# A change to a kernel

A Trainium2 kernel in raw Bass. Each change is traced through the code before it is run; then its result is given, and at the end why.

## The inputs

The reference program's inputs, by name, type and shape:

~~~text
x: float32 [16, 256, 256]
ctx_768: float32 [16, 120, 192]
mask_BxS_bf1: bool [16, 256]
mask_BxS2_bf1: bool [16, 120]
L0_xattn_Wq: float32 [256, 512]
L0_xattn_Wk: float32 [192, 512]
L0_xattn_Wv: float32 [192, 512]
L0_xattn_Wo: float32 [512, 256]
L0_xattn_bo: float32 [256]
L0_ffn_weight: float32 [256, 256]
L0_ffn_bias: float32 [256]
L1_xattn_w_q: float32 [256, 256]
L1_xattn_b_q: float32 [256]
L1_xattn_w_k: float32 [192, 256]
L1_xattn_b_k: float32 [256]
L1_xattn_w_v: float32 [192, 256]
L1_xattn_b_v: float32 [256]
L1_xattn_w_o: float32 [256, 256]
L1_xattn_b_o: float32 [256]
L1_ffn_gate_w: float32 [16, 256]
L1_ffn_expert_w: float32 [16, 256, 256]
L1_ffn_expert_b: float32 [16, 256]
L2_xattn_Wq: float32 [256, 1024]
L2_xattn_Wk: float32 [192, 1024]
L2_xattn_Wv: float32 [192, 1024]
L2_xattn_Wout: float32 [1024, 256]
L2_xattn_bout: float32 [256]
L2_ffn_ternary_weight: int32 [256, 256]
L2_ffn_bias: float32 [256]
L2_ffn_act_scale: float32 []
L3_xattn_Wq: float32 [256, 128]
L3_xattn_Wk: float32 [192, 128]
L3_xattn_Wv: float32 [192, 256]
L3_xattn_W_film_in: float32 [256, 512]
L3_xattn_b_film_in: float32 [512]
L3_xattn_W_film_out: float32 [256, 512]
L3_xattn_b_film_out: float32 [512]
L3_xattn_g_norm_in: float32 [256]
L3_xattn_b_norm_in: float32 [256]
L3_xattn_g_norm_out: float32 [256]
L3_xattn_b_norm_out: float32 [256]
L3_xattn_g_ffn: float32 [256]
L3_xattn_b_ffn: float32 [256]
L3_xattn_W1: float32 [256, 1024]
L3_xattn_b1: float32 [1024]
L3_xattn_W2: float32 [1024, 256]
L3_xattn_b2: float32 [256]
L3_xattn_log_dt: float32 [256]
L3_xattn_A_re: float32 [256, 64]
L3_xattn_A_im: float32 [256, 64]
L3_xattn_C_re: float32 [256, 64]
L3_xattn_C_im: float32 [256, 64]
L3_xattn_D_skip: float32 [256]
L3_xattn_mod_gate: float32 []
L3_ffn_Wr: float32 [8, 256]
L3_ffn_Wqkv: float32 [8, 256, 384]
L3_ffn_Wo: float32 [8, 128, 256]
~~~

## The kernel

This version passes the check below. Parts that the changes do not touch are left out, as marked.

~~~python
from contextlib import ExitStack
import numpy as np
import concourse.bass as bass
# ... lines 4 to 9 stand in the diff
ALU = mybir.AluOpType
ACT = mybir.ActivationFunctionType
AX = mybir.AxisListType
P = 128
B, S, D = 16, 256, 256
NCTX, DC = 120, 192
LANES = S // P
TILES = B * LANES
DK = D // P
CP = DC // 2
LN_EPS = 1e-5
ROUND = 1.5 * 2.0 ** 23
class Counter:
    def __init__(self, sem):
        self.sem, self.base = sem, 0
    def count(self, n):
        return self.base + n + 1
class Chain:
    def __init__(self, eng, sem):
        self.eng, self.sem, self.n = eng, sem, 0
    def restart(self):
        if self.n:
            self.eng.sem_clear(self.sem)
        self.n = 0
    def restart_always(self):
        self.eng.sem_clear(self.sem)
        self.n = 0
    def link(self, instruction):
        self.n += 1
        instruction.then_inc(self.sem, 1)
        self.eng.wait_ge(self.sem, self.n)
# ... lines 41 to 48 left out
class Whole:
    def __init__(self, nc, io, ctx):
        self.nc, self.io = nc, io
        self.x_res = ctx.enter_context(nc.sbuf_tensor("x_res", [P, TILES + 1, D], F32))
        self.ident = ctx.enter_context(nc.sbuf_tensor("ident", [P, P], F32))
        self.ident16 = ctx.enter_context(nc.sbuf_tensor("ident16", [P, P], BF16))
        self.ones = ctx.enter_context(nc.sbuf_tensor("ones", [P, P], F32))
# ... lines 56 to 58 left out
        self.mean_var = ctx.enter_context(nc.sbuf_tensor("mean_var", [P, LANES, 2], F32))
# ... lines 60 to 68 left out
    def lane(self, s):
        return self.psum[:, 4 * s:4 * s + 4, :]
    def advance(self, **events):
        for name, n in events.items():
            self.counters[name].base += n
LOOKED_BACK = ("x_updated", "kv_ready", "exped", "attn_ready", "gated_used", "prob_t_psum", "prob_t_ready",
               "prob_t_ready2", "film_out_ready", "xn_kept", "xn_t_psum", "gather_psum", "gather_kept", "rope_kept")
def load_x(nc, w):
    loaded = w.counter("inputs_loaded")
    for name in LOOKED_BACK:
        w.counter(name).base = 1
    with nc.Block() as block:
        @block.sync
        def _(sp):
# ... lines 83 to 85 left out
            step = TILES // 4
            for c in range(4):
                sp.dma_start(w.x_res[:, c * step:(c + 1) * step, :],
                             x_tiles[:, c * step:(c + 1) * step, :]).then_inc(loaded.sem, 16)
            sp.dma_start(w.ident[:, :], w.io["ident"]).then_inc(loaded.sem, 16)
            sp.wait_ge(loaded.sem, 16 * 5)
        @block.vector
        def _(dve):
            dve.memset(w.ones[:, :], 1.0)
            dve.memset(w.x_res[:, TILES, :], 0.0)
# ... lines 96 to 98 left out
            dve.tensor_copy(w.ident16[:, :], w.ident[:, :])
    loaded.base += 16 * 5
def store_x(nc, w, out):
    stored = w.counter("output_stored")
    with nc.Block() as block:
        @block.sync
        def _(sp):
            out_tiles = out.rearrange("b (l p) d -> p (b l) d", p=P)
            step = TILES // 4
            for c in range(4):
                sp.dma_start(out_tiles[:, c * step:(c + 1) * step, :],
                             w.x_res[:, c * step:(c + 1) * step, :]).then_inc(stored.sem, 16)
            sp.wait_ge(stored.sem, 16 * 4)
def layernorm_stats(dve, w, chain, u, s):
    chain.link(dve.bn_stats(w.stats[:, s, :], w.x_res[:, u, :]))
    dve.bn_aggr(w.mean_var[:, s, :], w.stats[:, s, :]).then_inc(w.counter("stats_ready").sem, 1)
def layernorm_rstd(pool, w, chain, u, s):
    pool.wait_ge(w.counter("stats_ready").sem, w.counter("stats_ready").count(u))
    chain.link(pool.tensor_tensor(w.rstd[:, s:s + 1], w.mean_var[:, s, 1:2], w.eps[:, 0:1], ALU.add))
    pool.tensor_tensor(w.rstd[:, s:s + 1], w.rstd[:, s:s + 1], w.neg_half[:, 0:1],
                       ALU.pow).then_inc(w.counter("rstd_ready").sem, 1)
def layernorm_apply(dve, w, xn, u, s):
    dve.wait_ge(w.counter("rstd_ready").sem, w.counter("rstd_ready").count(u))
    return dve.tensor_scalar(xn, w.x_res[:, u, :], w.mean_var[:, s, 0:1], w.rstd[:, s:s + 1],
                             ALU.subtract, ALU.mult)
def transpose_tile(pe, w, xn, bank, ident):
    for k in range(DK):
        last = pe.transpose(bank[:, k * P:(k + 1) * P], xn[:, k * P:(k + 1) * P], ident)
    return last
def attention_stage(tag, heads, dim, q_w, k_w, v_w, o_w, o_b, q_b=None, k_b=None, v_b=None):
# ... lines 129 to 132 left out
    scale = float(dim) ** -0.5
    def stage(nc, w, ctx):
        io = w.io
        def sb(name, shape, dt=F32):
            return ctx.enter_context(nc.sbuf_tensor(f"{tag}_{name}", shape, dt))
# ... lines 138 to 149 left out
        xn = sb("xn", [P, LANES, D])
        xn_t = sb("xn_t", [P, LANES, DK, P])
        q_t = sb("q_t", [P, LANES, parts, P])
        top = sb("top", [P, LANES, per, parts])
        total = sb("total", [P, LANES, per, parts])
# ... lines 155 to 160 left out
        loaded = w.counter("weights_loaded")
# ... lines 162 to 187 left out
        all_loaded = loaded.base + 16 * len(loads)
        sig = w.counter
        ctx_copied, kv_ready, kv_copied = sig("ctx_copied"), sig("kv_ready"), sig("kv_copied")
        xn_ready, xn_t_psum, xn_t_ready = sig("xn_ready"), sig("xn_t_psum"), sig("xn_t_ready")
        q_psum, q_ready = sig("q_psum"), sig("q_ready")
        scores_psum, shifted, exped = sig("scores_psum"), sig("shifted"), sig("exped")
        inverse_ready, normalised = sig("inverse_ready"), sig("normalised")
# ... lines 195 to 199 left out
        with nc.allow_non_contiguous_dma(reason="padded weights"), nc.Block() as block:
# ... lines 201 to 208 left out
            def _(pool):
# ... lines 210 to 217 left out
                with pool.Fori(0, B) as i:
# ... lines 219 to 223 left out
                    for s in range(LANES):
                        u = i * LANES + s
                        pool.wait_ge(inverse_ready.sem, inverse_ready.count(u))
                        pool.tensor_tensor(
                            prob[:, s, :, :, :], prob[:, s, :, :, :],
                            total[:, s, :, :].unsqueeze(3).to_broadcast([P, per, parts, NCTX]),
                            ALU.mult).then_inc(normalised.sem, 1)
# ... lines 231 to 279 left out
            def _(act):
                act.wait_ge(loaded.sem, all_loaded)
                with act.Fori(0, B) as i:
# ... lines 283 to 294 left out
                    for s in range(LANES):
                        u = i * LANES + s
                        act.wait_ge(shifted.sem, shifted.count(u))
                        act.activation(prob[:, s, :, :, :], prob[:, s, :, :, :], ACT.Exp,
                                       scale=scale).then_inc(exped.sem, 1)
# ... lines 300 to 306 left out
            def _(pe):
                pe.wait_ge(loaded.sem, all_loaded)
                with pe.Fori(0, B) as i:
# ... lines 310 to 334 left out
                    pe.wait_ge(kv_copied.sem, kv_copied.base + 2 * i + 2)
                    for s in range(LANES):
# ... lines 337 to 342 left out
                        last.then_inc(scores_psum.sem, 1)
                    for s in range(LANES):
                        pe.wait_ge(normalised.sem, normalised.count(i * LANES + s))
# ... lines 346 to 366 left out
        loaded.base = all_loaded
        if padded:
            cleared.base += 1
        w.advance(ctx_copied=B, kv_ready=B, kv_copied=2 * B)
# ... lines 371 to 375 left out
def quantised_stage(tag, prepare):
    per_token = tag == "int8"
    def stage(nc, w, ctx):
        io = w.io
        def sb(name, shape, dt=F32):
            return ctx.enter_context(nc.sbuf_tensor(f"{tag}_{name}", shape, dt))
# ... lines 382 to 385 left out
        xn = sb("xn", [P, LANES, D])
# ... lines 387 to 392 left out
        sig = w.counter
        xn_ready, xn_t_psum, xn_t_ready = sig("xn_ready"), sig("xn_t_psum"), sig("xn_t_ready")
        out_psum, x_updated, x_biased = sig("out_psum"), sig("x_updated"), sig("x_biased")
        with nc.Block() as block:
# ... lines 397 to 409 left out
            def _(dve):
                chain = Chain(dve, w.chains["dve"])
                with dve.Fori(0, B) as i:
                    for s in range(LANES):
                        layernorm_stats(dve, w, chain, i * LANES + s, s)
                    for s in range(LANES):
# ... lines 416 to 431 left out
                        dve.tensor_scalar(x_q[:, s, :], xn[:, s, :], 127.0, None,
                                          ALU.min).then_inc(xn_ready.sem, 1)
# ... lines 434 to 449 left out
            def _(act):
                with act.Fori(0, B) as i:
                    for s in range(LANES):
                        u = i * LANES + s
                        act.wait_ge(xn_t_psum.sem, xn_t_psum.count(u))
                        act.activation(x_qt[:, s, :, :],
                                       w.lane(s)[:, 0, 0:P].bitcast(BF16).rearrange("p (k t) -> p k t", t=P),
                                       ACT.Copy).then_inc(xn_t_ready.sem, 1)
            @block.tensor
            def _(pe):
                with pe.Fori(0, B) as i:
                    for s in range(LANES):
                        pe.wait_ge(xn_ready.sem, xn_ready.count(i * LANES + s))
                        transpose_tile(pe, w, x_q[:, s, :], w.lane(s)[:, 0, 0:P].bitcast(BF16),
                                       w.ident16[:, :]).then_inc(xn_t_psum.sem, 1)
                    for s in range(LANES):
                        u = i * LANES + s
                        pe.wait_ge(xn_t_ready.sem, xn_t_ready.count(u))
                        for k in range(DK):
                            last = pe.matmul(w.lane(s)[:, 1, 0:D], x_qt[:, s, k, :], w_t[:, k, :],
                                             start=(k == 0), stop=(k == DK - 1))
                        last.then_inc(out_psum.sem, 1)
        w.advance(**{name: TILES for name in (
            "stats_ready", "rstd_ready", "xn_ready", "xn_t_psum", "xn_t_ready", "out_psum",
            "x_updated", "x_biased")})
    return stage
def prepare_int8(nc, w, sb, w_t, w_scale, bias):
    weight = sb("weight", [P, DK, D])
# ... lines 478 to 481 left out
    loaded, quantised, turned = w.counter("weights_loaded"), w.counter("w_quantised"), w.counter("w_turned")
    all_loaded = loaded.base + 32
    with nc.Block() as block:
        @block.sync
        def _(sp):
            sp.dma_start(weight[:, :, :], w.io["L0_ffn_weight"].rearrange("(m p) n -> p m n", p=P)
# ... lines 488 to 491 left out
        def _(dve):
            chain = Chain(dve, w.chains["dve"])
            dve.wait_ge(loaded.sem, all_loaded)
            chain.link(dve.tensor_reduce(amax[:, :], weight[:, :, :], AX.X, ALU.max,
                                         apply_absolute_value=True))
            chain.link(dve.tensor_scalar(amax[:, :], amax[:, :], 1e-8, 1.0 / 127.0, ALU.max, ALU.mult))
            chain.link(dve.reciprocal(inverse[:, :], amax[:, :]))
            for m in range(DK):
                chain.link(dve.tensor_scalar(weight[:, m, :], weight[:, m, :], inverse[:, m:m + 1], ROUND,
                                             ALU.mult, ALU.add))
                chain.link(dve.tensor_scalar(weight[:, m, :], weight[:, m, :], ROUND, -128.0,
                                             ALU.subtract, ALU.max))
                chain.link(dve.tensor_scalar(w_q[:, m, :], weight[:, m, :], 127.0, None, ALU.min))
                chain.link(dve.tensor_scalar(diag[:, m, :], w.ident[:, :], amax[:, m:m + 1], None, ALU.mult))
            dve.engine_nop().then_inc(quantised.sem, 1)
            dve.wait_ge(turned.sem, turned.count(0))
# ... lines 508 to 510 left out
            chain.restart()
        @block.tensor
        def _(pe):
# ... lines 514 to 519 left out
            for m in range(DK):
                last = pe.matmul(w.psum[:, 1, m * P:(m + 1) * P], w.ones[:, :], diag[:, m, :],
                                 start=True, stop=True)
            last.then_inc(turned.sem, 1)
    loaded.base = all_loaded
    w.advance(w_quantised=1, w_turned=1)
def prepare_ternary(nc, w, sb, w_t, w_scale, bias):
    weight = sb("weight", [P, DK, D], I32)
    loaded = w.counter("weights_loaded")
    all_loaded = loaded.base + 48
    with nc.Block() as block:
        @block.sync
        def _(sp):
            sp.dma_start(weight[:, :, :], w.io["ternary_t"].rearrange("(k p) n -> p k n", p=P)
                         ).then_inc(loaded.sem, 16)
            sp.dma_start(bias[:, :], w.io["L2_ffn_bias"].partition_broadcast(P)).then_inc(loaded.sem, 16)
            sp.dma_start(w_scale[:, 0:1], w.io["act_scale"].partition_broadcast(P)).then_inc(loaded.sem, 16)
            sp.wait_ge(loaded.sem, all_loaded)
        @block.vector
        def _(dve):
            chain = Chain(dve, w.chains["dve"])
            dve.wait_ge(loaded.sem, all_loaded)
            chain.link(dve.tensor_scalar(w_scale[:, 0:1], w_scale[:, 0:1], 1e-5, None, ALU.max))
            chain.link(dve.reciprocal(w_scale[:, 1:2], w_scale[:, 0:1]))
            chain.link(dve.tensor_scalar(w_t[:, :, :], weight[:, :, :], -1.0, None, ALU.add))
            chain.restart()
    loaded.base = all_loaded
EXPERTS = 16
PAIRS = EXPERTS // 2
def experts_stage(nc, w, ctx):
    io = w.io
    def sb(name, shape, dt=F32):
# ... lines 552 to 561 stand in the diff
    best = sb("best", [P, LANES, 8])
    best_at = sb("best_at", [P, LANES, 8], U32)
    at = sb("at", [P, LANES, 2])
    pick = sb("pick", [P, LANES, 2, EXPERTS])
# ... lines 566 to 699 stand in the diff
    scale = 1.5 * float(dim) ** -0.5
    chunk = 4 * NCTX
    chunks = B // 4
    TURN = 4
    NORM_AT, TURN_AT, QUERY_AT = 2, 3, 5
    io = w.io
    def sb(name, shape, dt=F32):
        return ctx.enter_context(nc.sbuf_tensor(f"global_{name}", shape, dt))
    KEYS = B * NCTX
    KT = KEYS // P
    k_t = sb("k_t", [P, heads, KEYS])
    v = sb("v", [P, KT, inner])
    sig = w.counter
    loaded, projected, copied = sig("weights_loaded"), sig("kv_ready"), sig("kv_copied")
    with ExitStack() as once, nc.Block() as block:
        wk = once.enter_context(nc.sbuf_tensor("global_wk", [CP, 2, inner], F32))
        wv = once.enter_context(nc.sbuf_tensor("global_wv", [CP, 2, inner], F32))
        ctx_t = once.enter_context(nc.sbuf_tensor("global_ctx_t", [CP, 2, KEYS], F32))
        all_loaded = loaded.base + 48
        groups = [("k", h, c) for h in range(heads) for c in range(chunks)]
        groups += [("v", t, c) for t in range(KT) for c in range(inner // 512)]
        @block.sync
        def _(sp):
            for dst, src in ((wk[:, :, :], io["L2_xattn_Wk"].rearrange("(k p) n -> p k n", p=CP)),
                             (ctx_t[:, :, :], io["ctx_t"].rearrange("(k p) b j -> p k (b j)", p=CP)),
                             (wv[:, :, :], io["L2_xattn_Wv"].rearrange("(k p) n -> p k n", p=CP))):
                sp.dma_start(dst, src).then_inc(loaded.sem, 16)
# ... lines 727 to 752 left out
        def _(act):
            for n in range(1, len(groups), 2):
                act.wait_ge(projected.sem, projected.count(n))
                act.activation(*place(n), ACT.Copy).then_inc(sig("kv_copied2").sem, 1)
    loaded.base = all_loaded
    w.advance(kv_ready=len(groups), kv_copied=(len(groups) + 1) // 2, kv_copied2=len(groups) // 2)
    wq = sb("wq", [P, DK, inner])
    wo = sb("wo", [P, heads, D])
    xn = sb("xn", [P, D])
    xn_t = sb("xn_t", [P, DK, P])
    q_t = sb("q_t", [P, heads, P])
    top = sb("top", [P, chunks])
# ... lines 765 to 770 left out
    all_loaded = loaded.base + 32
    turns = [list(range(t * TURN, min((t + 1) * TURN, KT))) for t in range(chunks)]
    xn_ready, xn_t_psum, xn_t_ready = sig("xn_ready"), sig("xn_t_psum"), sig("xn_t_ready")
    q_psum, q_ready = sig("q_psum"), sig("q_ready")
    scores_psum, bias_ready, exped = sig("scores_psum"), sig("shifted"), sig("exped")
# ... lines 776 to 778 left out
    with nc.Block() as block:
# ... lines 780 to 785 left out
        def _(pool):
            chain = Chain(pool, w.chains["pool"])
            with pool.Fori(0, TILES + 1) as u:
                chain.restart_always()
                layernorm_rstd(pool, w, chain, u, 0)
            chain.restart_always()
        @block.vector
        def _(dve):
            chain = Chain(dve, w.chains["dve"])
            dve.wait_ge(loaded.sem, all_loaded)
            def maximum(n, h):
                for c in range(chunks):
                    dve.wait_ge(scores_psum.sem, scores_psum.count(n * chunks + c))
                    ins = dve.tensor_reduce(top[:, c:c + 1], w.psum[:, c, 0:chunk], AX.X, ALU.max)
                chain.link(ins)
                chain.link(dve.tensor_reduce(bias[:, h % 2:h % 2 + 1], top[:, :], AX.X, ALU.max))
                dve.tensor_scalar(bias[:, h % 2:h % 2 + 1], bias[:, h % 2:h % 2 + 1], -scale, None,
                                  ALU.mult).then_inc(bias_ready.sem, 1)
# ... lines 804 to 809 left out
            def output(u, h):
# ... lines 811 to 816 left out
                dve.scalar_tensor_tensor(w.x_res[:, u, :], w.psum[:, 7, 0:D], inverse[:, h % 2:h % 2 + 1],
                                         w.x_res[:, u, :], ALU.mult, ALU.add).then_inc(x_updated.sem, 1)
# ... lines 819 to 822 left out
            def normalise(u):
                layernorm_stats(dve, w, chain, u, 0)
                layernorm_apply(dve, w, xn[:, :], u, 0).then_inc(xn_ready.sem, 1)
# ... lines 826 to 850 left out
        def _(act):
            act.wait_ge(loaded.sem, all_loaded)
            def exponential(n, h):
                act.wait_ge(bias_ready.sem, bias_ready.count(n))
                for c in range(chunks):
                    act.activation(prob[:, h % 2, c * chunk:(c + 1) * chunk], w.psum[:, c, 0:chunk], ACT.Exp,
                                   bias=bias[:, h % 2:h % 2 + 1], scale=scale,
                                   accum_out=part_sum[:, h % heads, c:c + 1]).then_inc(exped.sem, 1)
            def normalised(u):
                act.wait_ge(xn_t_psum.sem, xn_t_psum.count(u))
                act.activation(xn_t[:, :, :], w.psum[:, 4, 0:D].rearrange("p (k t) -> p k t", t=P),
                               ACT.Copy).then_inc(xn_t_ready.sem, 1)
            normalised(0)
            exponential(0, 0)
            with act.Fori(0, TILES) as u:
                for h in range(heads):
                    n = u * heads + h
                    act.wait_ge(prob_t_psum.sem, prob_t_psum.count(n * chunks + 1))
                    act.activation(prob_t[:, 1, :, :], w.psum[:, 5, :].rearrange("p (k t) -> p k t", t=P),
                                   ACT.Copy).then_inc(odd_ready.sem, 1)
# ... lines 871 to 874 left out
                    act.activation(attn_t[:, h % 2, :], w.psum[:, 6, 0:P], ACT.Copy).then_inc(attn_ready.sem, 1)
        @block.tensor
        def _(pe):
            pe.wait_ge(loaded.sem, all_loaded)
            def scores(n, h, first=False):
                for c in range(chunks):
                    if not first:
                        pe.wait_ge(exped.sem, exped.count((n - 1) * chunks + c))
                    pe.matmul(w.psum[:, c, 0:chunk], q_t[:, h, :], k_t[:, h, c * chunk:(c + 1) * chunk],
                              start=True, stop=True).then_inc(scores_psum.sem, 1)
            def turn(n, h, t):
                if t == 0:
                    pe.wait_ge(exped.sem, exped.count(n * chunks + chunks - 1))
# ... lines 888 to 909 left out
            def normalised(u):
                pe.wait_ge(xn_ready.sem, xn_ready.count(u))
                transpose_tile(pe, w, xn[:, :], w.psum[:, 4, :], w.ident[:, :]).then_inc(xn_t_psum.sem, 1)
            def queries(u, c):
                pe.wait_ge(xn_t_ready.sem, xn_t_ready.count(u))
# ... lines 915 to 954 left out
    loaded.base = all_loaded
    n_heads = TILES * heads
    w.advance(**{name: TILES + 1 for name in ("stats_ready", "rstd_ready", "xn_ready", "xn_t_psum", "xn_t_ready")})
    w.advance(q_psum=2 * TILES + 2, q_ready=2 * TILES + 2, shifted=n_heads + 1)
    w.advance(scores_psum=(n_heads + 1) * chunks, exped=(n_heads + 1) * chunks)
    w.advance(**{name: n_heads for name in ("attn_psum", "attn_ready", "out_psum", "x_updated")})
    w.advance(prob_t_psum=n_heads * chunks, prob_t_ready=n_heads * 2, prob_t_ready2=n_heads * 2)
# ... lines 962 to 974 left out
FREQ = 2 * S
GROUP = P // SEQ_A
TWO_PI = 6.283185
def spectral_kernel(nc, w, ctx):
    io = w.io
    def keep(name, shape):
        return ctx.enter_context(nc.sbuf_tensor(f"ssm_{name}", shape, F32))
    by_cos, by_sin, by_last = (keep(n, [P, DK, D]) for n in ("by_cos", "by_sin", "by_last"))
    sig = w.counter
    loaded, gathered = sig("weights_loaded"), sig("lags_gathered")
    made, turned, spectra = sig("states_made"), sig("states_tanh"), sig("spectra_psum")
    lag_psum, lag_copied = sig("lag_psum"), sig("lag_copied")
    dve_done, act_done = sig("ssm_dve"), sig("ssm_act")
    with ExitStack() as once, nc.Block() as block:
        def sb(name, shape):
            return once.enter_context(nc.sbuf_tensor(f"ssm_{name}", shape, F32))
# ... lines 991 to 1000 left out
        n_loads = 12
        all_loaded = loaded.base + 16 * n_loads
# ... lines 1003 to 1017 left out
        def _(act):
# ... lines 1019 to 1026 left out
            for n, t in enumerate((sin, cos, half)):
                ins = act.activation(t[:, :], angle[:, n, :], ACT.Sin, scale=TWO_PI)
# ... lines 1029 to 1123 left out
    loaded.base = all_loaded
    gathered.base += 16 * GROUP
    w.advance(ssm_dve=4, ssm_act=7, states_made=1, lag_psum=1, lag_copied=1, spectra_psum=1)
    return by_cos, by_sin, by_last
def selective_stage(nc, w, ctx):
# ... lines 1129 to 1131 left out
    scale = float(dim) ** -0.5
    io = w.io
    by_cos, by_sin, by_last = spectral_kernel(nc, w, ctx)
    def sb(name, shape, dt=F32):
        return ctx.enter_context(nc.sbuf_tensor(f"sel_{name}", shape, dt))
# ... lines 1137 to 1143 left out
    gate = sb("gate", [P, 1])
# ... lines 1145 to 1161 left out
    top = sb("top", [P, heads, LANES])
    best = sb("best", [P, heads, LANES, 8])
    total = sb("total", [P, heads, LANES])
# ... lines 1165 to 1181 left out
    sig = w.counter
    loaded = sig("weights_loaded")
# ... lines 1184 to 1200 left out
    all_loaded = loaded.base + 16 * len(loads)
# ... lines 1202 to 1239 left out
    with nc.allow_non_contiguous_dma(reason="biases by partition"), nc.Block() as block:
# ... lines 1241 to 1281 left out
        def _(dve):
# ... lines 1283 to 1290 left out
            def stats(half, i, which, x):
                st, mean_var, _ = norms[half]
                for s in range(LANES):
                    ins = dve.bn_stats(st[:, s, :], x(s))
                link(ins)
                for s in range(LANES):
                    ins = dve.bn_aggr(mean_var[:, s, :], st[:, s, :])
                ins.then_inc(norm_events(half, i, which)[0].sem, 1)
            def normalise(half, i, which, x, to):
# ... lines 1300 to 1302 left out
                for s in range(LANES):
                    ins = dve.tensor_scalar(to[:, s, :], x(s), mean_var[:, s, 0:1], r[:, s:s + 1],
                                            ALU.subtract, ALU.mult)
                return ins
            def a(step, i, par):
# ... lines 1308 to 1322 left out
                if step == 3:
                    before(dve, "scores_psum", i)
                    shape = [P, heads, LANES, NCTX]
                    for s in range(LANES):
                        ins = dve.tensor_tensor(score[:, :, s, :], w.psum[:, 0:heads, s * NCTX:(s + 1) * NCTX],
# ... lines 1328 to 1334 left out
                    for turn in range(top_k // 8):
                        src = score if turn == 0 else rest
                        for hd, s in lanes:
                            ins = dve.max(best[:, hd, s, :], src[:, hd, s, :])
                        link(ins)
                        for hd, s in lanes:
                            ins = dve.match_replace(rest[:, hd, s, :], best[:, hd, s, :], src[:, hd, s, :],
                                                    -1.0e30)
                        link(ins)
                    dve.engine_nop().then_inc(c_["shifted"].sem, 1)
                if step == 4:
# ... lines 1346 to 1353 left out
                    for s in range(LANES):
                        ins = dve.tensor_scalar(mean[:, s, :], score[:, 0, s, :], total[:, 0, s:s + 1], None,
                                                ALU.mult)
                    link(ins)
                    for hd in range(1, heads):
                        for s in range(LANES):
                            ins = dve.scalar_tensor_tensor(mean[:, s, :], score[:, hd, s, :],
# ... lines 1361 to 1408 left out
        def _(act):
            act.wait_ge(loaded.sem, all_loaded)
            def a(step, i, par):
# ... lines 1412 to 1415 left out
                if step == 4:
                    before(act, "shifted", i)
                    act.activation(score[:, :, :, :], score[:, :, :, :], ACT.Exp, scale=scale)
                    act.activation(rest[:, :, :, :], rest[:, :, :, :], ACT.Exp,
                                   scale=scale).then_inc(c_["exped"].sem, 1)
# ... lines 1421 to 1431 left out
            def b(step, i, par):
# ... lines 1433 to 1436 left out
                if step == 3:
                    for c in range(4):
                        act.wait_ge(sig("hid_psum").sem, sig("hid_psum").count(i * 4 + c))
                        for m in range(2):
                            j = 2 * c + m
                            ins = act.activation(hid[:, j, :, :], w.psum[:, 4 + c, m * D:(m + 1) * D]
# ... lines 1443 to 1447 left out
        def _(pe):
            pe.wait_ge(loaded.sem, all_loaded)
            def a(step, i, par):
                if step == 0:
# ... lines 1452 to 1460 left out
                    for k in range(DK):
                        for s in range(LANES):
                            at = (k * LANES + s) * P
# ... lines 1464 to 1472 left out
                if step == 2:
                    before(pe, "kv_copied", i)
                    before(pe, "q_ready", i)
                    for s in range(LANES):
                        for hd in range(heads):
                            part = slice(hd * dim, (hd + 1) * dim)
                            last = pe.matmul(w.psum[:, hd, s * NCTX:(s + 1) * NCTX], q_t[part, s, :],
                                             k_t[part, :], start=True, stop=True)
                    last.then_inc(c_["scores_psum"].sem, 1)
                if step == 4:
# ... lines 1483 to 1492 left out
                    for n in range(2):
                        for s in range(LANES):
                            bank = w.psum[:, 2 * n + s, :]
# ... lines 1496 to 1499 left out
            def b(step, i, par):
# ... lines 1501 to 1516 left out
                if step == 2:
                    before(pe, "h_affine", i)
                    for k in range(DK):
                        for s in range(LANES):
                            at = (k * LANES + s) * P
# ... lines 1522 to 1543 left out
    loaded.base = all_loaded
    w.advance(**{name: B for name in once})
    w.advance(film_out_ready=B, hid_psum=4 * B, hid_ready=4 * B, stats_a=2 * B, rstd_a=2 * B, stats_b=2 * B,
              rstd_b=2 * B)
def chosen_attention_stage(nc, w, ctx):
    experts, slots, hp, rotate = 8, 32, 128, 64
    scale = float(hp) ** -0.5
    HALF = experts // 2
    GROUPS = 2
    io = w.io
    N = B * slots
    def sb(name, shape, dt=F32):
        return ctx.enter_context(nc.sbuf_tensor(f"cho_{name}", shape, dt))
# ... lines 1557 to 1565 left out
    iota = sb("iota", [P, slots])
# ... lines 1567 to 1571 left out
    best = sb("best", [P, 8])
    xn = sb("xn", [P, LANES, D])
    xn_t = sb("xn_t", [P, LANES, DK, P])
# ... lines 1575 to 1578 left out
    sig = w.counter
    loaded = sig("weights_loaded")
# ... lines 1581 to 1587 left out
    all_loaded = loaded.base + 16 * len(loads)
    xn_ready, xn_t_psum, xn_t_ready = sig("xn_ready"), sig("xn_t_psum"), sig("xn_t_ready")
    gate_psum, exped = sig("scores_psum"), sig("exped")
    stepped, turned = sig("choice_step"), sig("choice_turned")
# ... lines 1592 to 1680 left out
    loaded.base = all_loaded
    w.advance(choice_step=3, choice_turned=3)
# ... lines 1683 to 1727 left out
    w.advance(xn_kept=B, hot_ready=TILES, gather_psum=B, gather_kept=2 * B, rope_kept=2 * B)
# ... lines 1729 to 1774 left out
    w.advance(qkv_psum=experts, half_swapped=2 * experts, qkv_kept=experts, v_kept=experts)
# ... lines 1776 to 1778 left out
    top = sb("top", [P, GROUPS])
    total = sb("total", [P, GROUPS])
# ... lines 1781 to 1785 left out
    staged, scores_psum, shifted = sig("staged"), sig("scores_psum"), sig("shifted")
# ... lines 1787 to 1791 left out
    inverse_ready = sig("inverse_ready")
# ... lines 1793 to 1895 left out
    w.advance(staged=B)
# ... lines 1897 to 1917 left out
    last = np.cos(np.pi * t)
    with_last = sin.copy()
    with_last[:, 0] = last
    weight = np.where(f == 0, 1.0, 2.0) / FREQ
# ... lines 1922 to 1946 left out
    def turned(name, *axes):
        return np.ascontiguousarray(np.transpose(array(name), axes or None))
# ... lines 1949 to 1961 left out
    for part in ("A_re", "A_im", "C_re", "C_im"):
# ... lines 1963 to 1971 left out
    arrays, io = {}, {}
    for name, a in lay_out(inputs).items():
        arrays[f"in_{name}"] = a
        io[name] = nc.dram_tensor(f"in_{name}", a.shape, mybir.dt.from_np(a.dtype), kind="ExternalInput").ap()
# ... lines 1976 to 1979 left out
~~~

## The check

Each version is built for the chip and then run in the instruction-level simulator with its race detector on. The run must end, and the outputs must be finite and agree with the reference within bounds. A version can fail by a data race, a semaphore race, a deadlock, NaN or inf, wrong values, a read of memory that it has not written, or a refusal by the build. The simulator fills memory that was never written with NaN and refuses most reads of bytes that still belong to an earlier tile. The race detector takes semaphore waits and drains, with what follows from them, as order. Queue order serves between TensorE's matmuls and transposes, except in the row-tile case below; on another engine it does not order a compute instruction's write after an earlier compute instruction's read, whatever the distance. It also counts as data races, when nothing orders them, two engines on one PSUM bank and 32-partition quadrant, reads included; two matmuls from different row tiles of one tiling mode into one bank and quadrant; and two Pool instructions in which different Q7 cores both read or both write the same 16 partitions, the cores being counted from each operand's start partition. A wait on an engine's compute instruction covers its earlier compute instructions. Most reads of SBUF or PSUM bytes last written under another tensor's name are refused, padding included.

## Change 1, to the kernel above

~~~diff
--- before.py
+++ after.py
@@ -4,6 +4,7 @@
 from concourse import mybir
 F32 = mybir.dt.float32
 BF16 = mybir.dt.bfloat16
+F32R = mybir.dt.float32r
 I32 = mybir.dt.int32
 U32 = mybir.dt.uint32
 U8 = mybir.dt.uint8
@@ -552,10 +553,18 @@
         return ctx.enter_context(nc.sbuf_tensor(f"moe_{name}", shape, dt))
     gate = sb("gate", [P, DK, EXPERTS])
     we = sb("we", [P, DK, EXPERTS, D])
-    be = sb("be", [1, EXPERTS, D])
+    we_high = sb("we_high", [P, DK, EXPERTS, D], F32R)
+    we_low = sb("we_low", [P, DK, EXPERTS, D], F32R)
+    be = sb("be", [2, EXPERTS, D])
+    be_high = sb("be_high", [2, EXPERTS, D], F32R)
+    be_parts = sb("be_parts", [2, EXPERTS, D], F32R)
+    ones_r = sb("ones_r", [2, P], F32R)
+    is_low = sb("is_low", [2, 1])
     iota = sb("iota", [P, EXPERTS])
     xn = sb("xn", [P, LANES, D])
     xn_t = sb("xn_t", [P, LANES, DK, P])
+    xn_high = sb("xn_high", [P, LANES, DK, P], F32R)
+    xn_low = sb("xn_low", [P, LANES, DK, P], F32R)
     top = sb("top", [P, LANES])
     e = sb("e", [P, LANES, EXPERTS])
     total = sb("total", [P, LANES])
@@ -566,134 +575,190 @@
     weight = sb("weight", [P, LANES, EXPERTS])
     RING = 3
     gated = sb("gated", [P, RING, 2, D])
+    CUTS = 4
+    EC = EXPERTS // CUTS
     sig = w.counter
     loaded = sig("weights_loaded")
-    n_loads = 5
-    all_loaded = loaded.base + 16 * n_loads
+    few_loaded = loaded.base + 16 * 4
+    cut_loaded = [sig(f"cut{c}_loaded") for c in range(CUTS)]
+    high_ready, low_ready = sig("we_high_ready"), sig("we_low_ready")
+    bias_ready = sig("expert_bias_ready")
     xn_ready, xn_t_psum, xn_t_ready = sig("xn_ready"), sig("xn_t_psum"), sig("xn_t_ready")
+    parts_ready = sig("xn_parts_ready")
     gate_psum, shifted, exped = sig("scores_psum"), sig("shifted"), sig("exped")
     weights_ready = sig("inverse_ready")
     expert_psum, gated_ready, gated_used = sig("expert_psum"), sig("gated_ready"), sig("gated_used")
+    STATS_AT, NORM_AT, TURN_AT, GATE_AT, SHIFT_AT, EXP_AT, PICK_AT = 0, 1, 2, 4, 4, 5, 6
     with nc.Block() as block:
         @block.sync
         def _(sp):
             sp.dma_start(gate[:, :, :], io["gate_t"].rearrange("(k p) e -> p k e", p=P)).then_inc(loaded.sem, 16)
-            for k in range(DK):
-                sp.dma_start(we[:, k, :, :], io["expert_t"][k * P:(k + 1) * P, :, :]).then_inc(loaded.sem, 16)
-            sp.dma_start(be[:, :, :], io["L1_ffn_expert_b"].rearrange("(a e) n -> a e n", a=1)
-                         ).then_inc(loaded.sem, 16)
             sp.dma_start(iota[:, :], io["iota"][0:EXPERTS].partition_broadcast(P)).then_inc(loaded.sem, 16)
-            sp.wait_ge(loaded.sem, all_loaded)
+            for row in range(2):
+                sp.dma_start(be[row:row + 1, :, :], io["L1_ffn_expert_b"].rearrange("(a e) n -> a e n", a=1)
+                             ).then_inc(loaded.sem, 16)
+            for c in range(CUTS):
+                for k in range(DK):
+                    sp.dma_start(we[:, k, c * EC:(c + 1) * EC, :],
+                                 io["expert_t"][k * P:(k + 1) * P, c * EC:(c + 1) * EC, :]
+                                 ).then_inc(cut_loaded[c].sem, 16)
         @block.gpsimd
         def _(pool):
             chain = Chain(pool, w.chains["pool"])
+            def prepare(u, s):
+                layernorm_rstd(pool, w, chain, u, s)
+                pool.wait_ge(xn_t_ready.sem, xn_t_ready.count(u))
+                pool.tensor_tensor(xn_low[:, s, :, :], xn_t[:, s, :, :], xn_high[:, s, :, :].bitcast(F32),
+                                   ALU.subtract).then_inc(parts_ready.sem, 1)
+            prepare(0, 0)
             with pool.Fori(0, B) as i:
+                chain.restart_always()
                 for s in range(LANES):
-                    layernorm_rstd(pool, w, chain, i * LANES + s, s)
-                chain.restart()
+                    prepare(i * LANES + s + 1, 1 - s)
+            chain.restart_always()
         @block.vector
         def _(dve):
             chain = Chain(dve, w.chains["dve"])
-            dve.wait_ge(loaded.sem, all_loaded)
+            dve.wait_ge(loaded.sem, few_loaded)
+            def shift(u, s):
+                logits = w.lane(s)[:, 0, 0:EXPERTS]
+                dve.wait_ge(gate_psum.sem, gate_psum.count(u))
+                chain.link(dve.tensor_reduce(top[:, s:s + 1], logits, AX.X, ALU.max))
+                dve.tensor_scalar(e[:, s, :], logits, top[:, s:s + 1], None, ALU.subtract
+                                  ).then_inc(shifted.sem, 1)
+            def pick_two(u, s):
+                dve.wait_ge(exped.sem, exped.count(u))
+                chain.link(dve.tensor_reduce(total[:, s:s + 1], e[:, s, :], AX.X, ALU.add))
+                chain.link(dve.reciprocal(total[:, s:s + 1], total[:, s:s + 1]))
+                chain.link(dve.max(best[:, s, :], e[:, s, :]))
+                chain.link(dve.max_index(best_at[:, s, :], best[:, s, :], e[:, s, :]))
+                chain.link(dve.tensor_copy(at[:, s, :], best_at[:, s, 0:2]))
+                for n in range(2):
+                    chain.link(dve.tensor_scalar(pick[:, s, n, :], iota[:, :], at[:, s, n:n + 1],
+                                                 best[:, s, n:n + 1], ALU.is_equal, ALU.mult))
+                chain.link(dve.tensor_tensor(weight[:, s, :], pick[:, s, 0, :], pick[:, s, 1, :], ALU.add))
+                dve.tensor_scalar(weight[:, s, :], weight[:, s, :], total[:, s:s + 1], None,
+                                  ALU.mult).then_inc(weights_ready.sem, 1)
+            def add_pair(u, s, p):
+                n = u * PAIRS + p
+                if p > 0:
+                    dve.wait_ge(gated_used.sem, gated_used.count(n - 1))
+                dve.wait_ge(gated_ready.sem, gated_ready.count(n))
+                slot = (s * PAIRS + p) % RING
+                chain.link(dve.tensor_tensor(w.x_res[:, u, :], w.x_res[:, u, :], gated[:, slot, 0, :], ALU.add))
+                dve.tensor_tensor(w.x_res[:, u, :], w.x_res[:, u, :], gated[:, slot, 1, :],
+                                  ALU.add).then_inc(gated_used.sem, 1)
+            layernorm_stats(dve, w, chain, 0, 0)
+            dve.tensor_scalar(is_low[:, :], w.ident[0:2, 1:2], -1.0, None, ALU.mult)
+            dve.tensor_copy(ones_r[:, :], w.ones[0:2, :])
+            chain.link(dve.tensor_copy(be_high[:, :, :], be[:, :, :]))
+            dve.scalar_tensor_tensor(be_parts[:, :, :], be_high[:, :, :].bitcast(F32), is_low[:, :], be[:, :, :],
+                                     ALU.mult, ALU.add).then_inc(bias_ready.sem, 1)
+            layernorm_apply(dve, w, xn[:, 0, :], 0, 0).then_inc(xn_ready.sem, 1)
+            shift(0, 0)
+            for c in range(CUTS):
+                dve.wait_ge(high_ready.sem, high_ready.count(c))
+                part = (slice(None), slice(None), slice(c * EC, (c + 1) * EC), slice(None))
+                dve.tensor_tensor(we_low[part], we[part], we_high[part].bitcast(F32), ALU.subtract
+                                  ).then_inc(low_ready.sem, 1)
+            pick_two(0, 0)
+            chain.restart_always()
             with dve.Fori(0, B) as i:
-                for s in range(LANES):
-                    layernorm_stats(dve, w, chain, i * LANES + s, s)
-                for s in range(LANES):
-                    u = i * LANES + s
-                    layernorm_apply(dve, w, xn[:, s, :], u, s).then_inc(xn_ready.sem, 1)
-                for s in range(LANES):
-                    u = i * LANES + s
-                    logits = w.lane(s)[:, 0, 0:EXPERTS]
-                    dve.wait_ge(gate_psum.sem, gate_psum.count(u))
-                    chain.link(dve.tensor_reduce(top[:, s:s + 1], logits, AX.X, ALU.max))
-                    dve.tensor_scalar(e[:, s, :], logits, top[:, s:s + 1], None,
-                                      ALU.subtract).then_inc(shifted.sem, 1)
-                for s in range(LANES):
-                    u = i * LANES + s
-                    dve.wait_ge(exped.sem, exped.count(u))
-                    chain.link(dve.tensor_reduce(total[:, s:s + 1], e[:, s, :], AX.X, ALU.add))
-                    chain.link(dve.reciprocal(total[:, s:s + 1], total[:, s:s + 1]))
-                    chain.link(dve.max(best[:, s, :], e[:, s, :]))
-                    chain.link(dve.max_index(best_at[:, s, :], best[:, s, :], e[:, s, :]))
-                    chain.link(dve.tensor_copy(at[:, s, :], best_at[:, s, 0:2]))
-                    for n in range(2):
-                        chain.link(dve.tensor_scalar(pick[:, s, n, :], iota[:, :], at[:, s, n:n + 1],
-                                                     best[:, s, n:n + 1], ALU.is_equal, ALU.mult))
-                    chain.link(dve.tensor_tensor(weight[:, s, :], pick[:, s, 0, :], pick[:, s, 1, :], ALU.add))
-                    dve.tensor_scalar(weight[:, s, :], weight[:, s, :], total[:, s:s + 1], None,
-                                      ALU.mult).then_inc(weights_ready.sem, 1)
+                chain.restart_always()
                 for s in range(LANES):
                     u = i * LANES + s
                     for p in range(PAIRS):
-                        n = u * PAIRS + p
-                        if p > 0:
-                            dve.wait_ge(gated_used.sem, gated_used.count(n - 1))
-                        dve.wait_ge(gated_ready.sem, gated_ready.count(n))
-                        slot = (s * PAIRS + p) % RING
-                        chain.link(dve.tensor_tensor(w.x_res[:, u, :], w.x_res[:, u, :],
-                                                     gated[:, slot, 0, :], ALU.add))
-                        ins = dve.tensor_tensor(w.x_res[:, u, :], w.x_res[:, u, :], gated[:, slot, 1, :],
-                                                ALU.add)
-                        ins.then_inc(gated_used.sem, 1)
-                chain.restart()
+                        add_pair(u, s, p)
+                        if p == STATS_AT:
+                            layernorm_stats(dve, w, chain, u + 1, 1 - s)
+                        if p == NORM_AT:
+                            layernorm_apply(dve, w, xn[:, 1 - s, :], u + 1, 1 - s).then_inc(xn_ready.sem, 1)
+                        if p == SHIFT_AT:
+                            shift(u + 1, 1 - s)
+                        if p == PICK_AT:
+                            pick_two(u + 1, 1 - s)
+            chain.restart_always()
         @block.scalar
         def _(act):
+            def turned(u, s):
+                act.wait_ge(xn_t_psum.sem, xn_t_psum.count(u))
+                turned_xn = w.lane(s)[:, 0, 0:D].rearrange("p (k t) -> p k t", t=P)
+                act.activation(xn_t[:, s, :, :], turned_xn, ACT.Copy)
+                act.activation(xn_high[:, s, :, :], turned_xn, ACT.Copy).then_inc(xn_t_ready.sem, 1)
+            def exponential(u, s):
+                act.wait_ge(shifted.sem, shifted.count(u))
+                act.activation(e[:, s, :], e[:, s, :], ACT.Exp).then_inc(exped.sem, 1)
+            def gate_pair(u, s, p):
+                n = u * PAIRS + p
+                local = s * PAIRS + p
+                act.wait_ge(expert_psum.sem, expert_psum.count(n))
+                back = RING if local >= RING else local % RING + 1
+                act.wait_ge(gated_used.sem, gated_used.count(n - back))
+                for h in range(2):
+                    x = 2 * p + h
+                    last = act.activation(gated[:, local % RING, h, :],
+                                          w.lane(s)[:, 1 + p % 3, h * D:(h + 1) * D], ACT.Relu,
+                                          scale=weight[:, s, x:x + 1])
+                last.then_inc(gated_ready.sem, 1)
+            turned(0, 0)
+            for c in range(CUTS):
+                act.wait_ge(cut_loaded[c].sem, 16 * DK)
+                part = (slice(None), slice(None), slice(c * EC, (c + 1) * EC), slice(None))
+                act.activation(we_high[part], we[part], ACT.Copy).then_inc(high_ready.sem, 1)
+            exponential(0, 0)
             with act.Fori(0, B) as i:
-                for s in range(LANES):
-                    u = i * LANES + s
-                    act.wait_ge(xn_t_psum.sem, xn_t_psum.count(u))
-                    act.activation(xn_t[:, s, :, :], w.lane(s)[:, 0, 0:D].rearrange("p (k t) -> p k t", t=P),
-                                   ACT.Copy).then_inc(xn_t_ready.sem, 1)
-                for s in range(LANES):
-                    u = i * LANES + s
-                    act.wait_ge(shifted.sem, shifted.count(u))
-                    act.activation(e[:, s, :], e[:, s, :], ACT.Exp).then_inc(exped.sem, 1)
                 for s in range(LANES):
                     u = i * LANES + s
                     act.wait_ge(weights_ready.sem, weights_ready.count(u))
                     for p in range(PAIRS):
-                        n = u * PAIRS + p
-                        local = s * PAIRS + p
-                        act.wait_ge(expert_psum.sem, expert_psum.count(n))
-                        back = RING if local >= RING else local % RING + 1
-                        act.wait_ge(gated_used.sem, gated_used.count(n - back))
-                        for h in range(2):
-                            x = 2 * p + h
-                            last = act.activation(gated[:, local % RING, h, :],
-                                                  w.lane(s)[:, 1 + p % 3, h * D:(h + 1) * D], ACT.Relu,
-                                                  scale=weight[:, s, x:x + 1])
-                        last.then_inc(gated_ready.sem, 1)
+                        gate_pair(u, s, p)
+                        if p == TURN_AT:
+                            turned(u + 1, 1 - s)
+                        if p == EXP_AT:
+                            exponential(u + 1, 1 - s)
         @block.tensor
         def _(pe):
-            pe.wait_ge(loaded.sem, all_loaded)
+            def normalised(u, s):
+                pe.wait_ge(xn_ready.sem, xn_ready.count(u))
+                transpose_tile(pe, w, xn[:, s, :], w.lane(s)[:, 0, :], w.ident[:, :]).then_inc(xn_t_psum.sem, 1)
+            def logits(u, s):
+                pe.wait_ge(xn_t_ready.sem, xn_t_ready.count(u))
+                for k in range(DK):
+                    last = pe.matmul(w.lane(s)[:, 0, 0:EXPERTS], xn_t[:, s, k, :], gate[:, k, :],
+                                     start=(k == 0), stop=(k == DK - 1))
+                last.then_inc(gate_psum.sem, 1)
+            normalised(0, 0)
+            pe.wait_ge(loaded.sem, few_loaded)
+            logits(0, 0)
+            pe.wait_ge(bias_ready.sem, bias_ready.count(0))
+            pe.wait_ge(high_ready.sem, high_ready.count(CUTS - 1))
+            pe.wait_ge(low_ready.sem, low_ready.count(CUTS - 1))
             with pe.Fori(0, B) as i:
                 for s in range(LANES):
-                    pe.wait_ge(xn_ready.sem, xn_ready.count(i * LANES + s))
-                    transpose_tile(pe, w, xn[:, s, :], w.lane(s)[:, 0, :],
-                                   w.ident[:, :]).then_inc(xn_t_psum.sem, 1)
-                for s in range(LANES):
-                    pe.wait_ge(xn_t_ready.sem, xn_t_ready.count(i * LANES + s))
-                    for k in range(DK):
-                        last = pe.matmul(w.lane(s)[:, 0, 0:EXPERTS], xn_t[:, s, k, :], gate[:, k, :],
-                                         start=(k == 0), stop=(k == DK - 1))
-                    last.then_inc(gate_psum.sem, 1)
-                for s in range(LANES):
                     u = i * LANES + s
+                    pe.wait_ge(parts_ready.sem, parts_ready.count(u))
                     for p in range(PAIRS):
-                        n = u * PAIRS + p
                         bank = w.lane(s)[:, 1 + p % 3, :]
                         if p >= 3:
-                            pe.wait_ge(gated_ready.sem, gated_ready.count(n - 3))
+                            pe.wait_ge(gated_ready.sem, gated_ready.count(u * PAIRS + p - 3))
+                        pe.matmul(bank, ones_r[:, :], be_parts[:, 2 * p:2 * p + 2, :], start=True, stop=False)
                         for k in range(DK):
-                            pe.matmul(bank, xn_t[:, s, k, :], we[:, k, 2 * p:2 * p + 2, :],
-                                      start=(k == 0), stop=False)
-                        pe.matmul(bank, w.ones[0:1, :], be[:, 2 * p:2 * p + 2, :], start=False,
-                                  stop=True).then_inc(expert_psum.sem, 1)
-    loaded.base = all_loaded
-    w.advance(**{name: TILES for name in (
-        "stats_ready", "rstd_ready", "xn_ready", "xn_t_psum", "xn_t_ready", "scores_psum", "shifted",
-        "exped", "inverse_ready")})
-    w.advance(expert_psum=TILES * PAIRS, gated_ready=TILES * PAIRS, gated_used=TILES * PAIRS)
+                            pair = (slice(None), k, slice(2 * p, 2 * p + 2), slice(None))
+                            pe.matmul(bank, xn_low[:, s, k, :], we_high[pair], start=False, stop=False)
+                            pe.matmul(bank, xn_high[:, s, k, :], we_low[pair], start=False, stop=False)
+                            last = pe.matmul(bank, xn_high[:, s, k, :], we_high[pair], start=False,
+                                             stop=(k == DK - 1))
+                        last.then_inc(expert_psum.sem, 1)
+                        if p == TURN_AT:
+                            normalised(u + 1, 1 - s)
+                        if p == GATE_AT:
+                            logits(u + 1, 1 - s)
+    loaded.base = few_loaded
+    w.advance(**{name: TILES + 1 for name in (
+        "stats_ready", "rstd_ready", "xn_ready", "xn_t_psum", "xn_t_ready", "xn_parts_ready", "scores_psum",
+        "shifted", "exped", "inverse_ready")})
+    w.advance(expert_psum=TILES * PAIRS, gated_ready=TILES * PAIRS, gated_used=TILES * PAIRS,
+              we_high_ready=CUTS, we_low_ready=CUTS, expert_bias_ready=1)
 def global_attention_stage(nc, w, ctx):
     heads, dim = 8, 128
     inner = heads * dim
~~~

### Trace

1. Inventory, in diff order.
- Header: adds the dtype F32R.
- Tensors: `we_high`/`we_low` [P,2,16,256], `be` widened to 2 rows, `be_high`, `be_parts`, `ones_r`, `is_low`, `xn_high`/`xn_low` [P,2,2,128].
- Semaphores: `cut0..3_loaded`, `we_high_ready`, `we_low_ready`, `expert_bias_ready`, `xn_parts_ready`.
- sync: `loaded` now counts 4 DMAs; `we` comes in 4 cuts of 2 DMAs; the final wait is removed.
- Pool, DVE, ACT, PE: tile 0 becomes a prologue; tile u+1 is prepared inside tile u at fixed pairs.
- PE: the bias matmul comes first with K=2, then six F32R matmuls per pair.
- Tail: the counters advance by TILES+1.

2. Space. Bytes per partition: three `we` tensors 98,304; three [2,16,256] tensors 49,152, since the allocator reserves every partition; xn, xn_t, high and low 8,192; `gated` 6,144; `ones_r` 512; the rest under 1 KiB. That is about 163,200. `x_res` is 33·1024 = 33,792, and the identities and ones 1,280. About 198,300 results, against roughly 208 KiB = 212,992 usable. Unprinted persistent tensors would have to exceed 14 KB. Global attention's k_t and v alone take 120 KiB, so stages evidently release their space.

3. Loads. `few_loaded` is base+64: gate, iota and two `be` rows, exactly four DMAs. ACT waits `cut_loaded[c].sem, 16 * DK` = 32, the full sum of both DMAs of a cut. DVE reads `we` only after `high_ready`, which ACT posts after that wait. PE takes `gate` behind `few_loaded`. Removing sync's wait leaves no unguarded reader.

4. Bias arithmetic. `is_low` is -ident[0:2,1], so row 0 is 0 and row 1 is -1. `be_parts` row 0 becomes be rounded to F32R, row 1 be - be_high. The link on `be_high` covers the earlier `is_low` and `ones_r` writes on DVE, and `bias_ready` covers all for PE. With two rows of ones the K=2 product sums high and low. Is every byte read written first? `be` rows 0 and 1 each have a DMA; `be_high` and `be_parts` are written on both rows.

5. Operands. Every F32R matmul operand is written by a compute engine into an F32R tensor: `we_high`, `xn_high` by ACT, `we_low`, `be_parts`, `ones_r` by DVE, `xn_low` by Pool. Both sides of each matmul are F32R, and N = 512 fills one bank. Pool touches only SBUF. DVE inputs all start at partition 0. The Trainium skill states no further F32R shape rule, so a residual builder risk stays. Numerically only low·low is dropped, a tiny term.

6. Prologue order. DVE: stats(0), bias, apply(0), which needs rstd from Pool `prepare(0, 0)`. PE transposes; ACT `turned(0, 0)`; PE logits(0); DVE shift(0). ACT meanwhile does four cuts, DVE four low cuts, then ACT exponential(0), whose shifted(0) was posted before the low cuts. DVE pick_two(0) follows. PE waits high and low count 4. Does a cycle exist? No engine waits on something issued after its own waiting point.

7. Loop order, tile u. DVE p=0 stats(u+1); Pool must have left prepare(u), which needs `xn_t_ready(u)`, posted by ACT in tile u-1 at p=2. DVE p=1 apply(u+1) after gated_ready of pair 1. PE after pair 2 transposes; ACT after gate_pair 2 turns; PE pair 3 needs gated_ready of pair 0, already done. PE after pair 4 does logits; DVE after add 4 shifts; ACT after pair 5 does exp; DVE after add 6 picks; ACT's next tile waits weights_ready(u+1). Each target precedes its waiter, so the schedule advances.

8. PSUM bank 0 of lane 1-s. The transpose for u+1 overwrites logits of u-1; PE waits `xn_ready(u+1)`, after DVE's shift(u-1) reads. logits(u+1) waits `xn_t_ready(u+1)`, posted on ACT's second read, which covers the first. DVE reads after `gate_psum`. No two engines share the bank unordered.

9. Banks 1 to 3. For p≥3 PE waits gated_ready of p-3. For p<3 the last readers are ACT on tile u-2. Is the missing wait covered? PE waits `parts_ready.count(u)`; Pool posted it after xn_t_ready(u), which ACT posts in tile u-1 behind all gate pairs of u-2. For u=0 and u=1 no earlier expert use exists in this block. `start=True` on the bias clears only its own bank; the six following accumulate.

10. Reused SBUF slots. ACT writes xn_t/xn_high[1-s] for u+1: PE's reads for u-1 precede the transpose behind `xn_t_psum(u+1)`, and Pool's reads of u-1 precede parts_ready(u), which PE waited before that transpose. Pool's write of xn_low[1-s] waits xn_t_ready(u+1), so PE's reads for u-1 are covered the same way. xn[1-s]: DVE saw gate_psum(u-1), after PE's transpose. weight[1-s]: DVE saw every gated_ready of u-1. mean_var, rstd, e, total and top on their own engines have chain links or cross-engine waits between old read and new write.

11. `gated` ring. local 15 uses slot 0 and the next local 0 also slot 0; back = 1 waits gated_used(n-1). Local 1 has back 2, reaching local 15, which covers local 13. The code matches the removed version; gated_used is in `LOOKED_BACK`, so count(-1) = 1 at n=0 has a look-back base.

12. x_res. add_pair(u,0) writes after stats(u) and apply(u) read; shift's link completes them. Tile 31 prepares u+1 = 32: index TILES exists and is zeroed by `dve.memset(w.x_res[:, TILES, :], 0.0)`. Its variance is 0, eps keeps rstd finite, and the logits are 0.

13. Chains and counters. Every link waits its own increment, so each `restart_always` clears a settled semaphore. Increments: 1+32 = 33 for stats, rstd, xn, parts, scores, shifted, exped and inverse; 256 for the pair signals; 4, 4, 1 for the new ones. All equal the advances. Lazy creation of counters and the semaphore total stand in left-out lines.

14. Weighing. No fault follows from the printed lines. The riskiest access is PE's p<3 write into banks ACT read two tiles earlier, closed by `pe.wait_ge(parts_ready.sem, parts_ready.count(u))`. The remaining doubt is a builder rule on F32R operands. The forecast is that the version passes.

Verdict before the run: it passes the check (chance of passing: 82 in 100).

### Result

The version passed the check.

## Why change 1 passed

A near version failed with a semaphore race:

~~~text
SemaphoreRace: Activation (I-1339) waits for semaphore $137 cut_loaded >= 32, which can be met by SP (I-1029) (incremented it to 16), SP (I-1030) (incremented it to 32) and also by SP (I-1035) (incremented it to 112), SP (I-1036) (incremented it to 128): on hardware the wait may pass after either.
~~~

From that version to this one (the hunks that bear on the fault; 2 others are left out):

~~~diff
--- before.py
+++ after.py
@@ -581,5 +581,6 @@
     loaded = sig("weights_loaded")
     few_loaded = loaded.base + 16 * 4
-    cut_loaded, high_ready, low_ready = sig("cut_loaded"), sig("we_high_ready"), sig("we_low_ready")
+    cut_loaded = [sig(f"cut{c}_loaded") for c in range(CUTS)]
+    high_ready, low_ready = sig("we_high_ready"), sig("we_low_ready")
     bias_ready = sig("expert_bias_ready")
     xn_ready, xn_t_psum, xn_t_ready = sig("xn_ready"), sig("xn_t_psum"), sig("xn_t_ready")
@@ -601,6 +602,5 @@
                     sp.dma_start(we[:, k, c * EC:(c + 1) * EC, :],
                                  io["expert_t"][k * P:(k + 1) * P, c * EC:(c + 1) * EC, :]
-                                 ).then_inc(cut_loaded.sem, 16)
-            sp.wait_ge(cut_loaded.sem, cut_loaded.base + 16 * CUTS * DK)
+                                 ).then_inc(cut_loaded[c].sem, 16)
         @block.gpsimd
         def _(pool):
@@ -703,5 +703,5 @@
             turned(0, 0)
             for c in range(CUTS):
-                act.wait_ge(cut_loaded.sem, cut_loaded.base + 16 * DK * (c + 1))
+                act.wait_ge(cut_loaded[c].sem, 16 * DK)
                 part = (slice(None), slice(None), slice(c * EC, (c + 1) * EC), slice(None))
                 act.activation(we_high[part], we[part], ACT.Copy).then_inc(high_ready.sem, 1)
@@ -755,5 +755,4 @@
                             logits(u + 1, 1 - s)
     loaded.base = few_loaded
-    cut_loaded.base += 16 * CUTS * DK
     w.advance(**{name: TILES + 1 for name in (
         "stats_ready", "rstd_ready", "xn_ready", "xn_t_psum", "xn_t_ready", "xn_parts_ready", "scores_psum",
~~~

The most breakable new place is loading `we` in cuts. SP issues eight DMAs, two per cut, and ACT starts on a cut while later ones may be in flight. The line that keeps this right is `cut_loaded = [sig(f"cut{c}_loaded") for c in range(CUTS)]`, with `.then_inc(cut_loaded[c].sem, 16)` and `act.wait_ge(cut_loaded[c].sem, 16 * DK)`. Each semaphore receives 2 × 16 = 32 in total, so 32 can be reached only when both DMAs of that cut have finished.

The near version put all eight on one `cut_loaded`, 128 in total. The message says ACT's wait for 32, I-1339, can be met by I-1029 and I-1030, but also by I-1035 and I-1036. The first wait could thus pass on completions of later cuts.

The deciding rule is in the message, and the Trainium skill's DMA page agrees: a DMA's reads and writes are not ordered after an earlier DMA's writes, even through one engine, and one semaphore shared by DMAs in flight can reach a count before the earlier one has landed. That page advises a semaphore per in-flight slot. The old kernel waited for the whole load, `all_loaded`, where all increments are needed.

The rest holds through cross-engine waits such as `pe.wait_ge(parts_ready.sem, parts_ready.count(u))`. The run is a simulator pass; the chip was not run.

The trace in hindsight. The forecast was right. Step 3 decided the place where the near version broke: it counted 32 as the full sum of both DMAs of a cut, per semaphore. Steps 8 to 11 closed the slot and bank reuse between tiles with cross-engine waits and chain links that hold when recounted.

Step 14 ranked the p<3 bank write as riskiest, whereas the near version failed at the cut waits. Step 2's release of stage space, step 5's F32R rules and step 13's counter helper rested on left-out lines or a builder rule; the pass settles that this build fits and accepts those operands.

To carry over. When one bulk load with a single final wait is cut into several DMAs with a wait per cut, check that each wait needs every increment its semaphore can have received by then, save those ordered after the increments it counts; otherwise give each cut its own semaphore.
